# A change to a kernel

A Trainium2 kernel in Tile. Each change is traced through the code before it is run; then its result is given, and at the end why.

## The inputs

From the reference program:

~~~python
kernel_name = 'mk_adaln_attn_ffn_d1_seqx_r4_c226a1'
~~~

The reference program's inputs, by name, type and shape:

~~~text
x: float32 [8, 512, 256]
cond_1024: float32 [8, 256]
L0_cond_gate_w: float32 [768, 4]
L0_cond_gate_b: float32 [4]
L0_cond_time_w: float32 [256, 8]
L0_cond_time_b: float32 [8]
L0_cond_ew1: float32 [4, 256, 1024]
L0_cond_eb1: float32 [4, 1024]
L0_cond_ew2: float32 [4, 1024, 256]
L0_cond_eb2: float32 [4, 256]
L0_cond_sw1: float32 [256, 1024]
L0_cond_sb1: float32 [1024]
L0_cond_sw2: float32 [1024, 256]
L0_cond_sb2: float32 [256]
L0_attn_Wq: float32 [256, 512]
L0_attn_Wk: float32 [256, 512]
L0_attn_Wv: float32 [256, 512]
L0_attn_betas: float32 [1, 8, 1, 64]
L0_attn_Wo: float32 [512, 256]
L0_cond2_w_q: float32 [256, 256]
L0_cond2_b_q: float32 [256]
L0_cond2_w_k: float32 [256, 256]
L0_cond2_b_k: float32 [256]
L0_cond2_w_v: float32 [256, 256]
L0_cond2_b_v: float32 [256]
L0_cond2_w_o: float32 [256, 256]
L0_cond2_b_o: float32 [256]
L0_cond2_w_f1: float32 [256, 1024]
L0_cond2_b_f1: float32 [1024]
L0_cond2_w_f2: float32 [1024, 256]
L0_cond2_b_f2: float32 [256]
L0_cond2_w_ada: float32 [256, 1536]
L0_cond2_b_ada: float32 [1536]
L0_ffn_wqkv: float32 [2, 256, 1536]
L0_ffn_q_scale: float32 [2, 64]
L0_ffn_k_scale: float32 [2, 64]
L0_ffn_wo: float32 [2, 512, 256]
L0_ffn_ln_g: float32 [2, 256]
L0_ffn_ln_b: float32 [2, 256]
L0_ffn_w1: float32 [2, 256, 1364]
L0_ffn_b1: float32 [2, 1364]
L0_ffn_w2: float32 [2, 682, 256]
L0_ffn_b2: float32 [2, 256]
~~~

## The kernel

This version passes the check below. Parts that the changes do not touch are left out, as marked.

~~~python
import math
from contextlib import ExitStack
import numpy as np
import concourse.bass as bass
import concourse.tile as tile
from concourse import mybir
from concourse.masks import make_identity
from concourse._compat import with_exitstack
F32 = mybir.dt.float32
BF16 = mybir.dt.bfloat16
AF = mybir.ActivationFunctionType
ALU = mybir.AluOpType
AX = mybir.AxisListType
PSUM = bass.MemoryType.PSUM
P = 128
NB, SEQ, DIM = 8, 512, 256
NT = SEQ // P
NE, HID = 4, 1024
TOPK = 2
NFC = HID // P
HEAD, WRIST = SEQ // 3, 2 * (SEQ // 3)
AH, ADK, NSEG = 8, 64, 8
CH, CHD = 16, 16
LH, LDK = 8, 64
GHID = int(DIM * 4 * 2 / 3)
NGC = -(-GHID // P)
TAIL = GHID - (NGC - 1) * P
# ... lines 28 to 35 stand in the diff
BETA_RATIO = _beta(CHD / 2, 0.5) / _beta(DIM / 2, 0.5)
EPS = 1e-7
MAX_TANH = float(np.float32(1.0 - 1e-5))
MAX_LEN = math.atanh(MAX_TANH)
E_ROW = 4 * HID + NFC
C_BF1 = 0
C_LAYER = C_BF1 + NFC
LAYER_COLS = 4 + 2 * NGC
N_COLS = C_LAYER + 2 * LAYER_COLS
class Core:
    def __init__(self, tc):
        self.tc, self.nc = tc, tc.nc
    def mm(self, out, lhsT, rhs, start=True, stop=True):
        self.nc.tensor.matmul(out, lhsT=lhsT, rhs=rhs, start=start, stop=stop)
# ... lines 50 to 56 stand in the diff
        if not hold:
            live += [t for t in [next(tasks, None)] if t is not None]
        if not live:
            return
        said = [(t, next(t, StopIteration)) for t in live]
        live = [t for t, r in said if r is not StopIteration]
        hold = any(r is HOLD for _, r in said)
def persistent(k, pool):
    nc = k.nc
# ... lines 66 to 80 left out
def conditioning(k, A, gate):
    nc, tc = k.nc, k.tc
    k.pick = gate.tile([P, NB, TOPK, 4], F32, name="pick")
    k.erow = gate.tile([P, NB, TOPK], mybir.dt.int32, name="erow")
    k.w5T = gate.tile([NE + 1, NB], F32, name="w5T")
    with tc.tile_pool(name="c0", bufs=1, side="right") as p, tc.tile_pool(
        name="c0ps", bufs=1, space=PSUM
    ) as ps:
# ... lines 89 to 92 left out
        rows = p.tile([1, 3 * NE + 6 * DIM], F32, name="rows0")
# ... lines 94 to 96 left out
        for t, n in (
# ... lines 98 to 101 left out
            (rows, "rows0"),
# ... lines 103 to 115 left out
        for i in range(3):
# ... lines 117 to 120 left out
            k.mm(ada_ps, k.ones[:1, :NB], rows[:, 3 * NE :][:, sl], False, True)
# ... lines 122 to 142 left out
        k.mm(mod_ps[:, :NE], k.ones[:1, :NB], rows[:, :NE], False, True)
        for kc in range(2):
            k.mm(mod_ps[:, NE:], cT[:, 1, kc, :], tw[:, kc, :], kc == 0, False)
        k.mm(mod_ps[:, NE:], k.ones[:1, :NB], rows[:, NE : 3 * NE], False, True)
# ... lines 147 to 149 left out
        nc.vector.scalar_tensor_tensor(
            lg, mod[:, NE : 2 * NE], 1.0, mod[:, :NE], ALU.add, ALU.mult
# ... lines 152 to 155 left out
        sc = p.tile([NB, NE], F32, name="sc")
        nc.scalar.activation(sc, lg, AF.Exp, bias=st[:, 0:1])
        nc.vector.reduce_sum(st[:, 1:2], sc, AX.X)
        nc.vector.reciprocal(st[:, 2:3], st[:, 1:2])
        nc.vector.tensor_scalar_mul(sc, sc, st[:, 2:3])
        rank = p.tile([NB, NE], F32, name="rank")
        beat = p.tile([NB, NE], F32, name="beat")
        nc.vector.tensor_scalar(rank, sc, sc[:, 0:1], None, ALU.is_lt)
        for f in range(1, NE):
            nc.vector.tensor_scalar(beat, sc, sc[:, f : f + 1], None, ALU.is_lt)
            nc.vector.tensor_add(rank, rank, beat)
        for f in range(NE - 1):
            nc.vector.tensor_scalar(
                beat[:, f + 1 :], sc[:, f + 1 :], sc[:, f : f + 1], None, ALU.is_equal
# ... lines 170 to 173 left out
        nc.vector.tensor_scalar(beat, rank, float(TOPK), None, ALU.is_lt)
        nc.vector.tensor_mul(w5[:, :NE], beat, sc)
# ... lines 176 to 183 left out
        for j in range(TOPK):
            w, e = q[:, j, 2:3], q[:, j, 3:4]
            nc.vector.tensor_scalar(beat, rank, float(j), None, ALU.is_equal)
# ... lines 187 to 190 left out
            for i, off in ((0, 2.0), (1, 1.0)):
                nc.vector.tensor_scalar(
                    q[:, j, i : i + 1], e, off, w, ALU.not_equal, ALU.mult
# ... lines 194 to 205 left out
        nc.vector.tensor_scalar(
            k.erow, k.pick[:, :, :, 3], float(P), num[:, NE : NE + 1], ALU.mult, ALU.add
        )
def mixture(k, A, wS, pw, eb2, mask5):
    nc, tc = k.nc, k.tc
    with tc.tile_pool(name="a", bufs=2, side="right") as p, tc.tile_pool(
        name="aps", bufs=1, space=PSUM
    ) as ps:
        ones = p.tile([P, SEQ], F32, name="ones_row", bufs=1)
        nc.gpsimd.memset(ones, 1.0)
        for b in range(NB):
            wR = []
            for j in range(TOPK):
# ... lines 219 to 225 left out
                wR.append(w)
            wm = p.tile([P, TOPK, SEQ], F32, tag="wm", name="wm")
            for j in range(TOPK):
                for i, (lo, hi) in enumerate(((0, HEAD), (HEAD, WRIST), (WRIST, SEQ))):
# ... lines 230 to 232 left out
            xT = p.tile([P, 2, SEQ], F32, tag="xT", name="xT")
            for kc in range(2):
                tp = ps.tile([P, SEQ], F32, tag="tp", name="tp", bufs=1)
# ... lines 236 to 241 left out
            py = [ps.tile([P, SEQ], F32, tag="py", name="py", bufs=4) for _ in range(2)]
            todo = []
            def second(j, fc, hT):
                w2 = (wS if j < 0 else wR[j])[:, 2 * HID : 4 * HID]
                w2 = w2.rearrange("p (f d) -> p f d", f=NFC)
                for oc in range(2):
                    k.mm(
                        py[oc],
                        w2[:, fc, oc * P : (oc + 1) * P],
                        hT,
                        j < 0 and fc == 0,
                        False,
                    )
            for j in range(-1, TOPK):
                w = wS if j < 0 else wR[j]
                w1 = w[:, : 2 * HID].rearrange("p (c f) -> p c f", c=2)
                for fc in range(NFC):
                    ph = ps.tile([P, SEQ], F32, tag="ph", name="ph", bufs=3)
                    hT = p.tile([P, SEQ], F32, tag="hT", name="hT", bufs=4)
                    for kc in range(2):
                        k.mm(ph, w1[:, kc, fc * P : (fc + 1) * P], xT[:, kc, :], kc == 0, kc == 1)
                    nc.scalar.activation(
                        hT, ph, AF.Gelu_apprx_tanh, bias=w[:, 4 * HID + fc : 4 * HID + fc + 1]
# ... lines 265 to 267 left out
                    todo.append((j, fc, hT))
                    if len(todo) > 2:
                        second(*todo.pop(0))
            for t in todo:
                second(*t)
            m5 = p.tile([NE + 1, SEQ], F32, tag="m5", name="m5")
# ... lines 274 to 277 left out
def memory_attention(k, wB, betas):
# ... lines 279 to 284 left out
    with tc.tile_pool(name="b", bufs=2) as p, tc.tile_pool(
        name="bps", bufs=2, space=PSUM
    ) as ps:
        gate = p.tile([P, 2, AH * ADK], F32, name="gate", bufs=1)
        nc.scalar.activation(gate[:, 0, :], betas, AF.Sigmoid)
        nc.vector.tensor_scalar(gate[:, 1, :], gate[:, 0, :], -1.0, 1.0, ALU.mult, ALU.add)
# ... lines 291 to 295 left out
        pr = p.tile([P, AH, P], F32, name="pr", bufs=1)
        nc.gpsimd.memset(pr, 0.0)
# ... lines 298 to 306 left out
        def elu1(src, out):
            e = p.tile([P, SEQ], F32, tag="e", name="e")
            nc.scalar.activation(e, src, AF.Exp)
            nc.gpsimd.tensor_scalar_min(e, e, 1.0)
            nc.vector.scalar_tensor_tensor(out, src, 0.0, e, ALU.max, ALU.add)
        def project(b):
            qT = p.tile([P, np_, SEQ], F32, tag="qT", name="qT", bufs=1)
            kT = p.tile([P, np_, SEQ], F32, tag="kT", name="kT", bufs=1)
            sqT = p.tile([P, np_, SEQ], F32, tag="sqT", name="sqT", bufs=1)
# ... lines 316 to 326 left out
            for pair in range(np_):
                f = slice(pair * P, (pair + 1) * P)
                for w, dst in ((wk, kT), (wq, qT)):
# ... lines 330 to 332 left out
                    if w is wk:
                        skT = p.tile([P, SEQ], F32, tag="skT", name="skT")
                        elu1(pp, skT)
                        todo.append((pair, skT))
# ... lines 337 to 339 left out
                if pair:
                    flip(*todo.pop(0))
            for t in range(NT):
# ... lines 343 to 345 left out
                v2 = pp.rearrange("p (a h d) -> p a h d", a=np_, h=2)
                g2 = gate[:, 0, :].rearrange("p (a h d) -> p a h d", a=np_, h=2)
                for h in range(2):
                    nc.vector.tensor_mul(
                        vg[:, t, :, h * 65 : h * 65 + 64], v2[:, :, h, :], g2[:, :, h, :]
                    )
                nc.vector.tensor_mul(
                    v1[b % 2][:, t, :, :64],
                    pp.rearrange("p (h d) -> p h d", h=AH),
                    gate[:, 1, :].rearrange("p (h d) -> p h d", h=AH),
                )
                if t == 0:
                    flip(*todo.pop(0))
            for s in range(NSEG - 1):
# ... lines 360 to 367 left out
                for rows, o, i in ((slice(0, 64), 0, 0), (slice(64, P), 65, 64)):
                    nc.vector.tensor_add(
                        st[rows, s + 1, :, o : o + 65],
                        st[rows, s, :, o : o + 65],
                        inc[rows, :, i : i + 65],
                    )
            yield
        def attend(b, t):
            qT, kT, sqT = T[b]
            sc = big("sc").rearrange("p (h q) -> p h q", h=2)[:, :, : np_ * 64]
            sc = sc.rearrange("p h (a j) -> p h a j", a=np_)
            for half in range(2):
                s = slice(t * P + 64 * half, t * P + 64 * half + 64)
                for pair in range(np_):
                    for h in range(2):
                        r = slice(64 * h, 64 * h + 64)
                        k.mm(
                            sc[64 * half : 64 * half + 64, h, pair, :],
# ... lines 386 to 398 left out
            nc.vector.tensor_reduce(mx, sc, AX.X, ALU.max)
            sb = p.tile([P, 2, np_, 64], F32, tag="sb", name="sb")
            nc.vector.tensor_sub(sb, sc, mx.unsqueeze(3).to_broadcast([P, 2, np_, 64]))
            pt = pr.rearrange("p (a h) j -> p h a j", h=2)
# ... lines 403 to 419 left out
            for h in range(AH):
                k.tr(tp[:, h, :], pr[:, h, :])
# ... lines 422 to 424 left out
            dot = big("dot").rearrange("p (h j) -> p h j", h=AH)
            for h in range(AH):
                k.mm(dot[:, h, :65], prT[:, h, :], v1[b % 2][:, t, h, :])
            rl = p.tile([P, AH], F32, tag="rl", name="rl")
            nc.vector.reciprocal(rl, dot[:, :, 64])
            d = p.tile([P, AH, 64], F32, tag="d", name="d")
            nc.vector.tensor_mul(
                d, dot[:, :, :64], rl.unsqueeze(2).to_broadcast([P, AH, 64])
# ... lines 433 to 443 left out
            for c in range(4):
                k.mm(o, attT[:, c, :], wo[:, c, :], c == 0, c == 3)
            x = k.X[:, b * NT + t, :]
            nc.vector.tensor_add(x, x, o)
            nc.sync.dma_start(out=k.x1[b, t * P : (t + 1) * P, :], in_=x)
        def tasks():
            for b in range(NB):
                yield project(b)
# ... lines 452 to 464 stand in the diff
    def new(self, n, tag):
        bufs = 1 if n > 3 * NT and tag != "h2" else 2
        return self.pool.tile([P, n], F32, tag=f"{self.name}_{tag}{n}", name=tag, bufs=bufs)
    def inverse(self, n2, tag):
        nc, w = self.k.nc, n2.shape[1]
        c, r = self.new(w, f"{tag}c"), self.new(w, f"{tag}r")
        nc.vector.tensor_scalar_max(c, n2, EPS * EPS)
        if w <= NT:
# ... lines 473 to 479 stand in the diff
        n = self.new(n2.shape[1], f"{tag}n")
        self.k.nc.vector.tensor_mul(n, c, r)
        return n, r
    def shorten(self, n2, by=1.0, tag="sh"):
        _, r = yield from self.inverse(n2, tag)
        self.k.nc.vector.tensor_scalar(r, r, MAX_LEN * by, by, ALU.mult, ALU.min)
        return r
    def log(self, n2):
# ... lines 488 to 508 stand in the diff
    nc, tc = k.nc, k.tc
    D = DIM
    wqkv = wC[:, : 6 * D].rearrange("p (c f) -> p c f", c=2)
    wo = wC[:, 6 * D : 8 * D].rearrange("p (c f) -> p c f", c=2)
    w1 = wC[:, 8 * D : 16 * D].rearrange("p (c f) -> p c f", c=2)
    w2 = wC[:, 16 * D :].rearrange("p (c f) -> p c f", c=NFC)
    b_qkv, b_o, b_f2 = rows[:, : 3 * D], rows[:, 3 * D : 4 * D], rows[:, 4 * D :]
    nq = CH // 4
    with tc.tile_pool(name="c", bufs=1, side="right") as p, tc.tile_pool(
        name="csm", bufs=2, side="right"
    ) as sm, tc.tile_pool(name="cps", bufs=1, space=PSUM) as ps:
        qk_tok = [p.tile([P, 2, NT, 4, 32], F32, name=f"qk_tok{i}") for i in range(2)]
        v_aug = [p.tile([P, NT, 4, 32], F32, name=f"v_aug{i}") for i in range(4)]
        for i, t in enumerate(v_aug):
# ... lines 523 to 528 left out
        S, Q = {}, {}
        norms = {n: Norms(k, sm, n) for n in ("b", "m", "e0", "e1")}
        def bank(name):
            return ps.tile([P, 512], F32, tag="bank", name=name, bufs=7)
        def ada_rows(b, lo, n, tag):
            out = p.tile([P, n, D], F32, tag=tag, name=tag)
            nc.sync.dma_start(
                out=out.rearrange("p n d -> p (n d)"),
                in_=k.ada[b : b + 1, lo * D : (lo + n) * D].to_broadcast([P, n * D]),
# ... lines 538 to 545 stand in the diff
            mv = mv.rearrange("p (t c) -> p t c", t=NT)
            for t in range(NT):
                nc.vector.bn_stats(bn[:, t, :], xs[t])
                nc.vector.bn_aggr(mv[:, t, :], bn[:, t, :])
                if t == 1:
# ... lines 551 to 560 stand in the diff
            nc.vector.tensor_mul(a, a, var)
# ... lines 562 to 580 stand in the diff
            out = p.tile([P, 2, SEQ], F32, tag="vT", name="vT", bufs=2)
            for kc in range(2):
# ... lines 583 to 636 stand in the diff
                    nc.vector.scalar_tensor_tensor(
                        xs[t - 1], u[:, t - 1, :], cb[:, t - 1 : t], xs[t - 1],
                        ALU.mult, ALU.add,
                    )
                if t < NT:
                    nc.scalar.activation(xs[t], xs[t], AF.Copy, scale=e[:, t : t + 1])
                yield
        def tiles(b):
            return [k.X[:, b * NT + t, :] for t in range(NT)]
        def begin(b):
            nm = norms["b"]
            rows = ada_rows(b, 0, 2, "ada_a")
            v = p.tile([P, NT, D], F32, tag="v_b", name="v")
            v2, x2 = yield from modulated(nm, tiles(b), rows[:, 0, :], rows[:, 1, :], v)
            f = yield from nm.shorten(v2)
            vT = yield from flip(v)
            u = p.tile([P, NT, 3 * D], F32, tag="u_b", name="u", bufs=2)
            h2 = nm.new(NT * 48, "h2")
            sq = {}
            halves = [(t, lo, hi) for t in range(NT) for lo, hi in ((0, 512), (512, 768))]
            for i in range(len(halves) + 4):
                if i >= 4 and i % 2 == 0:
                    t = i // 2 - 2
                    nc.vector.reduce_sum(
                        h2[:, t * 48 : (t + 1) * 48],
                        sq.pop(t).rearrange("p (h d) -> p h d", d=CHD),
                        AX.X,
                    )
                if i >= 3 and i % 2 and i // 2 - 1 < NT:
                    t = i // 2 - 1
                    sq[t] = p.tile([P, 3 * D], F32, tag="sq", name="sq")
                    nc.scalar.activation(sq[t], u[:, t, :], AF.Square)
                if 1 <= i <= len(halves):
                    t, lo, hi = halves[i - 1]
                    nc.vector.scalar_tensor_tensor(
                        u[:, t, lo:hi], pp, f[:, t : t + 1], b_qkv[:, lo:hi], ALU.mult, ALU.add
                    )
                if i < len(halves):
                    t, lo, hi = halves[i]
# ... lines 676 to 682 stand in the diff
            c2 = nm.new(NT * 3, "c2")
            nc.vector.tensor_mul(c2, cf, cf)
            h3 = h2.rearrange("p (s h) -> p s h", h=CH)
            wide = lambda a: a.unsqueeze(2).to_broadcast([P, NT * 3, CH])
            nc.vector.tensor_mul(h3, h3, wide(c2))
            yield
            fh = yield from nm.shorten(h2)
            fh3 = fh.rearrange("p (s h) -> p s h", h=CH)
            nc.vector.tensor_mul(fh3, fh3, wide(cf))
            S[b] = dict(u=u, fh=fh, x2=x2)
        def heads(g):
            b, a = divmod(g, nq)
            u = S[b]["u"].rearrange("p t (i h d) -> p i t h d", i=3, d=CHD)
# ... lines 696 to 701 stand in the diff
                    dst[:, :, :, :CHD],
# ... lines 703 to 708 stand in the diff
            for i in range(3):
                if i:
                    dst = p.tile([P, SEQ], F32, tag="qk"[i - 1] + "T", name="qkT", bufs=2)
                    nc.scalar.copy(dst, tps.pop(0))
                    Q[g].append(dst)
                if i < 2:
                    tps.append(bank("qkT"))
                    for t in range(NT):
                        k.tr(
# ... lines 718 to 724 stand in the diff
                for h in range(4):
                    k.mm(
                        oT[32 * h : 32 * h + 32, :],
                        v_aug[g % 4][:, jt, h, :],
                        pts[h // 2][:, h % 2, :],
                        jt == 0,
# ... lines 731 to 739 stand in the diff
                b, a = divmod(g, nq)
                tp = bank("oTok")
# ... lines 742 to 748 stand in the diff
                    S[b]["o"] = p.tile([P, NT, D], F32, tag="o", name="o", bufs=2)
                o = S[b]["o"][:, :, 4 * a * CHD : 4 * (a + 1) * CHD]
                nc.vector.tensor_mul(
                    o.rearrange("p t (h d) -> p t h d", h=4),
                    tp[:, :, :, :CHD],
# ... lines 754 to 760 stand in the diff
                for jt in range(NT):
                    pts, ss = [], []
                    for h in range(4):
                        s = bank("s")
                        r = slice(32 * h, 32 * h + CHD)
                        k.mm(s, kT[r, jt * P : (jt + 1) * P], qT[r, :])
                        ss.append(s)
                    for h in range(4):
                        if h % 2 == 0:
                            pts.append(p.tile([P, 2, SEQ], F32, tag="pt", name="pt", bufs=4))
# ... lines 771 to 774 left out
                    pend.append((g, jt, pts, oT))
                    if len(pend) > 1:
                        values(*pend.pop(0))
                    yield
            values(*pend.pop(0))
            yield
        def middle(b):
            nm, o, x2, xs = norms["m"], S[b]["o"], S[b]["x2"], tiles(b)
            gate = ada_rows(b, 2, 1, "ada_m")[:, 0, :]
            h2 = nm.new(NT * CH, "oh2")
            for t in range(NT + 1):
                if t:
                    nc.vector.reduce_sum(
                        h2[:, (t - 1) * CH : t * CH],
                        sq.rearrange("p (h d) -> p h d", d=CHD),
# ... lines 790 to 796 stand in the diff
            nc.vector.tensor_mul(h2, h2, w)
            nc.vector.tensor_mul(h2, h2, w)
            o2 = nm.new(NT, "o2")
            nc.vector.reduce_sum(o2, h2.rearrange("p (t h) -> p t h", h=CH), AX.X)
            f = yield from nm.shorten(o2)
            w3 = w.rearrange("p (t h) -> p t h", h=CH)
            nc.vector.tensor_mul(w3, w3, f.unsqueeze(2).to_broadcast([P, NT, CH]))
            for i in range(2):
# ... lines 805 to 808 left out
                eng.tensor_mul(o3, o3, w2c.unsqueeze(2).to_broadcast([P, 2 * CH, CHD]))
            yield
            oT = yield from flip(o)
            acc = [nm.new(NT, f"j_{i}") for i in ("u2", "a2", "xa")]
            pps = {}
            def project():
                for t in range(NT):
                    pps[t] = bank("wo")[:, :D]
# ... lines 817 to 824 stand in the diff
            for _ in sums(xs, o, gate, acc, evict, lambda t: t in pps):
                next(pr, None)
                yield
            yield from joined(nm, xs, x2, o, acc)
            waiting.append(b)
        def end(b):
            nm, xs = norms[f"e{b % 2}"], tiles(b)
            rows = ada_rows(b, 3, 2, "ada_e")
            v = p.tile([P, NT, D], F32, tag="v_e", name="v", bufs=2)
            v2, x2 = yield from modulated(nm, xs, rows[:, 0, :], rows[:, 1, :], v)
            f = yield from nm.shorten(v2)
            for t in range(NT):
                nc.scalar.activation(v[:, t, :], v[:, t, :], AF.Copy, scale=f[:, t : t + 1])
            yield
# ... lines 839 to 865 stand in the diff
                    for fc in range(NFC):
                        k.mm(
                            pp, uT[:, fc, t * P : (t + 1) * P], w2[:, fc, :], fc == 0, fc == NFC - 1
                        )
                        if fc == NFC // 2 - 1:
                            yield
# ... lines 872 to 893 stand in the diff
                yield
# ... lines 895 to 918 stand in the diff
    np_ = LH // 2
    I, D = LH * LDK, DIM
    nt = 2 * NB * NT
    with tc.tile_pool(name="d", bufs=1) as p, tc.tile_pool(
        name="dsm", bufs=2
    ) as sm, tc.tile_pool(name="dps", bufs=1, space=PSUM) as ps:
        win32 = p.tile([P, 2 * P], F32, tag="scl", name="win32")
        nc.gpsimd.dma_start(out=win32, in_=A["cst_win"])
# ... lines 927 to 931 left out
        W, S = {}, {}
# ... lines 933 to 937 left out
        def load_attention(l):
            wqkv = p.tile([P, 2, 3 * I], F32, tag="wqkv", name="wqkv", bufs=2)
            nc.sync.dma_start(out=wqkv, in_=A["w_qkv"][l].rearrange("p (c f) -> p c f", c=2))
            wo = p.tile([P, 4, D], F32, tag="wo", name="wo", bufs=2)
            nc.scalar.dma_start(
                out=wo, in_=A["w_d"][l][:, : 4 * D].rearrange("p (c f) -> p c f", c=4)
# ... lines 944 to 952 left out
        def load_ffn(l):
            w1 = p.tile([P, 2, W1_COLS], F32, tag="w1", name="w1")
            w2 = p.tile([P, NGC, D], F32, tag="w2", name="w2w")
            m = 4 * D + 2 * W1_COLS
            nc.sync.dma_start(
                out=w1, in_=A["w_d"][l][:, 4 * D : m].rearrange("p (c f) -> p c f", c=2)
# ... lines 959 to 962 left out
            b2 = p.tile([P, D], F32, tag="b2", name="b2", bufs=2)
            nc.gpsimd.dma_start(out=b2, in_=A["rows_d"][l].to_broadcast([P, D]))
            W["w1", l], W["w2", l], W["b2", l] = w1, w2, b2
        def project(m):
# ... lines 967 to 969 left out
            if t == 0:
                hT = p.tile([P, 2, SEQ + 2], F32, tag="hT", name="hT", bufs=2)
                nc.gpsimd.memset(hT[:, 1, 0:1], 0.0)
                S["hT"] = hT
                S["kT", n] = p.tile([P, np_, SEQ], F32, tag="kT", name="kT", bufs=2)
# ... lines 975 to 985 left out
            for i, o in enumerate((*pqk, pv)):
# ... lines 987 to 996 left out
            heads = lambda a: a.rearrange("p (s h d) -> p s h d", s=2, h=LH)
# ... lines 998 to 1002 left out
            t1, t2, sq = tmp("t1"), tmp("t2"), tmp("sq")
            for i in range(2):
                cs = slice(i * I, (i + 1) * I)
                nc.scalar.copy(qk[:, cs], pqk[i])
                nc.vector.tensor_mul(
                    heads(t1)[:, i],
# ... lines 1009 to 1011 left out
            x, y2 = heads(qk), heads(t2)
            nc.gpsimd.tensor_mul(y2[:, :, :, :h], x[:, :, :, h:], tab(1, 0, h))
            nc.gpsimd.tensor_mul(y2[:, :, :, h:], x[:, :, :, :h], tab(1, h, LDK))
            for i in range(2):
                cs = slice(i * I, (i + 1) * I)
                nc.scalar.activation(sq[:, cs], qk[:, cs], AF.Square)
            nc.scalar.copy(v[:, :, :LDK], pv.rearrange("p (h d) -> p h d", h=LH))
            ss = sm.tile([P, 2 * LH], F32, tag="ss", name="ss")
            nc.vector.reduce_sum(ss, sq.rearrange("p (h d) -> p h d", d=LDK), AX.X)
            nc.vector.tensor_scalar_max(ss, ss, 1e-24)
            rn = sm.tile([P, 2 * LH], F32, tag="rn", name="rn", bufs=4)
            rsqrt(nc, ss, rn, sm.tile([P, 2 * LH], F32, tag="rt", name="rt"))
# ... lines 1024 to 1038 left out
        def attend(m):
# ... lines 1040 to 1044 left out
            pr = p.tile([P, np_, 2, nw * P], F32, tag="pr", name="pr")
            nmx = sm.tile([P, np_, 2], F32, tag="nmx", name="nmx")
            for half in range(2):
                sc = [
                    bank("sc").rearrange("p (a j) -> p a j", a=2)[:, :, : nw * P]
                    for _ in range(2)
                ]
                for h in range(2):
                    k.mm(sc[h], identb, win[:, :, (2 - nw) * P :], True, False)
                for a in range(2):
                    pair = 2 * half + a
                    for h in range(2):
                        r = slice(64 * h, 64 * h + 64)
                        k.mm(
                            sc[h][:, a, :],
# ... lines 1060 to 1065 left out
                for h in range(2):
                    nc.vector.tensor_reduce(nmx[:, pairs, h], sc[h], AX.X, ALU.max, negate=True)
# ... lines 1068 to 1072 left out
                for h in range(2):
                    for a in range(2):
                        pair = 2 * half + a
                        i = 2 * pair + h
                        nc.scalar.activation(
                            pr[:, pair, h, :],
                            sc[h][:, a, :],
# ... lines 1080 to 1085 left out
            flat = pr.rearrange("p a h j -> p (a h j)")
# ... lines 1087 to 1096 left out
            po = [
                bank("o")[:, : 4 * (LDK + 1)].rearrange("p (h d) -> p h d", h=4) for _ in range(2)
# ... lines 1099 to 1118 left out
            oT = p.tile([P, 4, P], F32, tag="oT", name="oT")
            for c in range(4):
                k.tr(tp[:, c * P : (c + 1) * P], o[:, c * P : (c + 1) * P])
            nc.vector.tensor_copy(oT, tp.rearrange("p (c t) -> p c t", c=4))
            yield
            pp = bank("wo")[:, :D]
            for c in range(4):
                k.mm(pp, oT[:, c, :], wo[:, c, :], c == 0, c == 3)
            y = k.X[:, b * NT : (b + 1) * NT, :]
            nc.vector.tensor_add(y[:, t, :], y[:, t, :], pp)
            if t == 0:
                h = S["h", n] = p.tile([P, NT, D], F32, tag="h", name="h", bufs=2)
# ... lines 1131 to 1135 left out
        def ffn(n):
# ... lines 1137 to 1141 left out
            if l == 1:
                x1 = p.tile([P, NT, D], F32, tag="x1", name="x1")
# ... lines 1144 to 1156 left out
            for t in range(NT):
                for o, i in ((h[:, t, :P], y[:, t, :P]), (h[:, t, P:], h[:, t, P:])):
                    nc.vector.tensor_scalar(
                        o, i, mv[:, t, 0:1], rs[:, 1, t : t + 1], ALU.subtract, ALU.mult
                    )
            hT = p.tile([P, 2, SEQ], F32, tag="hnT", name="hnT")
            for kc in range(2):
# ... lines 1164 to 1166 left out
                nc.vector.tensor_scalar(
                    hT[:, kc, :], tp, cols(kc), cols(2 + kc), ALU.mult, ALU.add
# ... lines 1169 to 1171 left out
            g = p.tile([P, NGC, SEQ], F32, tag="g", name="g")
            def gated(pa, pg, c, rows, grows):
                gl = p.tile([P, SEQ], F32, tag="gl", name="gl", bufs=2)
                r = slice(0, rows)
                nc.scalar.activation(gl[r], pg, AF.Gelu, bias=cols(4 + NGC + c, grows))
                nc.vector.scalar_tensor_tensor(
                    g[r, c, :], pa, cols(4 + c, r), gl[r], ALU.add, ALU.mult
# ... lines 1179 to 1193 left out
            for t in range(NT):
                pp = bank("w2")[:, :D]
# ... lines 1196 to 1212 left out
        def advance(fs):
            fs[:] = [f for f in fs if next(f, StopIteration) is not StopIteration]
        for m in range(-ahead, nt + 9):
            if 0 <= m < nt:
                attends.append(attend(m))
            advance(attends)
            if m + ahead < nt:
                projects.append(project(m + ahead))
            advance(projects)
            n, t = divmod(m - 7, NT)
            if t == 0 and 0 <= n < 2 * NB:
                ffns.append(ffn(n))
# ... lines 1225 to 1230 left out
def stack_kernel(ctx: ExitStack, tc: tile.TileContext, A, out: bass.AP):
# ... lines 1232 to 1235 left out
    k.x1 = dram.tile([NB, SEQ, DIM], F32, name="x1d")
    persistent(k, ctx.enter_context(tc.tile_pool(name="keep", bufs=1)))
    load_x(k, A)
    with tc.tile_pool(name="gate", bufs=1) as gate, tc.tile_pool(name="cc", bufs=1) as cc:
        k.ccT = cc.tile([P, NB, 2, SEQ], F32, name="ccT")
        with tc.tile_pool(name="wb", bufs=1) as pb:
            with tc.tile_pool(name="wa", bufs=1, side="right") as pa:
                wS = pa.tile([P, E_ROW], F32, name="wS")
                eb2 = pa.tile([NE + 1, DIM], F32, name="eb2")
                mask5 = pa.tile([NE + 1, SEQ], F32, name="mask5")
                for i, (lo, hi) in enumerate(((0, 2 * HID), (2 * HID, E_ROW))):
                    eng = nc.scalar if i % 2 else nc.sync
                    eng.dma_start(out=wS[:, lo:hi], in_=A["w_s"][:, lo:hi])
                conditioning(k, A, gate)
# ... lines 1250 to 1253 left out
                nc.sync.dma_start(out=wB, in_=A["w_b"])
                nc.gpsimd.dma_start(out=betas, in_=A["betas"].to_broadcast([P, AH * ADK]))
                mixture(k, A, wS, pa, eb2, mask5)
            memory_attention(k, wB, betas)
    with tc.tile_pool(name="wc", bufs=1) as pc:
        wC = pc.tile([P, 24 * DIM], F32, name="wC")
        rows = pc.tile([P, 5 * DIM], F32, name="rows_c")
        nc.gpsimd.dma_start(out=rows, in_=A["rows_c"].to_broadcast([P, 5 * DIM]))
        for i, (lo, hi) in enumerate(((0, 6), (6, 8), (8, 16), (16, 24))):
# ... lines 1263 to 1269 stand in the diff
    c = -(-r // P)
    out = np.zeros((c * P, n), w.dtype)
    out[:r] = w
    return out.reshape(c, P, n).transpose(1, 0, 2).reshape(P, c * n)
def _col(v):
    return _rows(v[:, None])
def _shape_constants():
    f32 = np.float32
    c = {}
    tok = np.arange(SEQ)
    hp = (tok < HEAD) | (tok >= WRIST)
    wp = tok >= HEAD
    g = np.stack([np.full(SEQ, 1 / SEQ), hp / hp.sum(), wp / wp.sum()], -1).astype(f32)
    c["cst_gsum"] = g.reshape(NT, P, 3).transpose(1, 0, 2)
    m = np.ones((NE + 1, SEQ), f32)
# ... lines 1285 to 1293 left out
    sc = ((half + 0.4 * LDK) / (1.4 * LDK)) ** ((t - SEQ // 2) / (P // 2))
    dup = lambda a: np.concatenate([a, a], -1)
    neg = lambda a: np.concatenate([-a, a], -1)
    rot = np.stack(
        [
            np.stack([8.0 * dup(np.cos(fr) * sc), dup(np.cos(fr) / sc)], 1),
            np.stack([8.0 * neg(np.sin(fr) * sc), neg(np.sin(fr) / sc)], 1),
# ... lines 1301 to 1307 left out
def _pack(I):
    f = lambda p, n: I[f"L0_{p}_{n}"]
# ... lines 1310 to 1324 left out
    qkv = lambda s: [f("cond2", f"{s}_{n}") for n in "qkv"]
# ... lines 1326 to 1330 left out
    d["rows_c"] = np.concatenate(qkv("b") + [f("cond2", "b_o"), f("cond2", "b_f2")])[None]
    nl = 2
    def gate(w):
# ... lines 1334 to 1337 left out
    d["w_d"] = np.stack(
        [
            np.concatenate(
                [_rows(f("ffn", "wo")[l]), _rows(gate(f("ffn", "w1")[l])), _rows(f("ffn", "w2")[l])],
# ... lines 1342 to 1364 left out
def kernel(**inputs):
    import concourse.bacc as bacc
    from concourse.bass_utils import run_bass_kernel_spmd
    nc = bacc.Bacc("TRN2", target_bir_lowering=False, num_devices=1)
    arrays, A = {}, {}
    for n, a in _pack({n: np.asarray(v) for n, v in inputs.items()}).items():
        arrays[f"in_{n}_dram"] = a
        A[n] = nc.dram_tensor(
# ... lines 1373 to 1379 stand in the diff
~~~

## The check

Each version is built for the chip and then run in the instruction-level simulator with its race detector on. The run must end, and the outputs must be finite and agree with the reference within bounds. A version can fail by a data race, a semaphore race, a deadlock, NaN or inf, wrong values, a read of memory that it has not written, or a refusal by the build. The simulator fills memory that was never written with NaN and refuses most reads of bytes that still belong to an earlier tile. Tile gives a tile its slot at its first write; tiles of one tag take their slots in the order in which the code first writes them, while other ready work may be reordered; a deadlock over slots is found when the kernel is built. The race detector takes semaphore waits and drains, with what follows from them, as order. Queue order serves between TensorE's matmuls and transposes, except in the row-tile case below; on another engine it does not order a compute instruction's write after an earlier compute instruction's read, whatever the distance. It also counts as data races, when nothing orders them, two engines on one PSUM bank and 32-partition quadrant, reads included; two matmuls from different row tiles of one tiling mode into one bank and quadrant; and two Pool instructions in which different Q7 cores both read or both write the same 16 partitions, the cores being counted from each operand's start partition. A wait on an engine's compute instruction covers its earlier compute instructions. Most reads of SBUF or PSUM bytes last written under another tensor's name are refused, padding included.

## Change 1, to the kernel above

~~~diff
--- before.py
+++ after.py
@@ -28,8 +28,8 @@
 GATE_AT = 64
 W1_COLS = 2 * (NGC - 1) * P + GATE_AT + TAIL
 NEG = -1e30
-BEGIN_AHEAD = 36
-HEADS_AHEAD = 5
+BEGIN_AHEAD = 43
+HEADS_AHEAD = 7
 END_AT = 3
 def _beta(a, b):
     return math.exp(math.lgamma(a) + math.lgamma(b) - math.lgamma(a + b))
@@ -50,7 +50,7 @@
     def tr(self, out, in_):
         n = in_.shape[0]
         self.nc.tensor.transpose(out, in_, self.ident[:n, :n])
-HOLD = "hold"
+HOLD, URGENT, BULK = "hold", "urgent", "bulk"
 def pipeline(tasks):
     tasks, live, hold = iter(tasks), [], False
     while True:
@@ -452,13 +452,26 @@
                 for t in range(NT):
                     yield attend(b, t)
         pipeline(tasks())
-def rsqrt(nc, x, y, t):
+def rsqrt_steps(nc, x, y, t):
     bits = lambda a: a.bitcast(mybir.dt.int32)
     nc.vector.tensor_scalar(bits(y), bits(x), -0.5, float(0x5F3759DF), ALU.mult, ALU.add)
-    for _ in range(3):
+    for i in range(3):
+        if i:
+            yield
         nc.vector.tensor_mul(t, x, y)
         nc.vector.scalar_tensor_tensor(t, t, -0.5, y, ALU.mult, ALU.mult)
         nc.vector.scalar_tensor_tensor(y, t, 1.5, y, ALU.add, ALU.mult)
+def rsqrt(nc, x, y, t):
+    for _ in rsqrt_steps(nc, x, y, t):
+        pass
+def returned(gen):
+    while True:
+        try:
+            next(gen)
+        except StopIteration as end:
+            yield end.value
+            return
+        yield None
 class Norms:
     def __init__(self, k, pool, name):
         self.k, self.pool, self.name = k, pool, name
@@ -473,7 +486,7 @@
             nc.gpsimd.tensor_tensor(r, c, self.k.mhalf.to_broadcast([P, w]), ALU.pow)
             yield
         else:
-            rsqrt(nc, c, r, self.new(w, f"{tag}t"))
+            yield from rsqrt_steps(nc, c, r, self.new(w, f"{tag}t"))
         return c, r
     def length(self, n2, tag):
         c, r = yield from self.inverse(n2, tag)
@@ -488,21 +501,23 @@
         nc, w = self.k.nc, n2.shape[1]
         n, r = yield from self.length(n2, "lg")
         y, y2, a, b, m, s = (self.new(w, f"log{i}") for i in range(6))
+        stt = nc.vector.scalar_tensor_tensor
         nc.vector.tensor_scalar_min(y, n, MAX_TANH)
         nc.scalar.activation(a, y, AF.Ln, bias=1.0, scale=1.0)
         nc.scalar.activation(b, y, AF.Ln, bias=1.0, scale=-1.0)
         nc.vector.tensor_mul(y2, y, y)
-        nc.vector.tensor_scalar(s, y2, 1.0 / 11, 1.0 / 9, ALU.mult, ALU.add)
-        for d in (7, 5, 3, 1):
-            nc.vector.tensor_mul(s, s, y2)
-            nc.vector.tensor_scalar_add(s, s, 1.0 / d)
-        nc.vector.tensor_mul(s, s, y)
         nc.vector.tensor_scalar(m, y, 0.2, None, ALU.is_lt)
+        nc.vector.tensor_scalar_mul(s, y2, 1.0 / 11)
+        stt(s, s, 1.0 / 9, y2, ALU.add, ALU.mult)
+        yield
+        for d in (7, 5, 3):
+            stt(s, s, 1.0 / d, y2, ALU.add, ALU.mult)
+        stt(s, s, 1.0, y, ALU.add, ALU.mult)
         yield
         nc.vector.tensor_sub(a, a, b)
-        nc.vector.scalar_tensor_tensor(s, a, -0.5, s, ALU.mult, ALU.add)
+        stt(s, a, -0.5, s, ALU.mult, ALU.add)
         nc.vector.tensor_mul(s, s, m)
-        nc.vector.scalar_tensor_tensor(s, a, 0.5, s, ALU.mult, ALU.add)
+        stt(s, a, 0.5, s, ALU.mult, ALU.add)
         nc.vector.tensor_mul(s, s, r)
         return s
 def hyperbolic(k, wC, rows):
@@ -538,8 +553,13 @@
             )
             return out
         def square_sum(src, out):
-            junk = p.tile([P, D], F32, tag="junk", name="junk", bufs=2)
+            junk = p.tile([P, D], F32, tag="junk", name="junk")
             nc.scalar.activation(junk, src, AF.Square, accum_out=out)
+        def dot(a, b, out):
+            junk = p.tile([P, D], F32, tag="junkv", name="junkv")
+            nc.vector.scalar_tensor_tensor(
+                junk, a, 1.0, b, ALU.mult, ALU.mult, accum_out=out
+            )
         def modulated(nm, xs, sh, sc, v):
             bn, mv = nm.new(NT * 6, "bn"), nm.new(NT * 2, "mv")
             bn = bn.rearrange("p (t c) -> p t c", t=NT)
@@ -551,10 +571,16 @@
                     yield
             mean, var = mv[:, :, 0], mv[:, :, 1]
             x2 = sm.tile([P, NT], F32, tag=f"{nm.name}_x2", name="x2", bufs=4)
-            nc.vector.tensor_mul(x2, mean, mean)
-            nc.vector.tensor_add(x2, x2, var)
-            nc.vector.tensor_scalar_mul(x2, x2, float(D))
-            g = yield from nm.log(x2)
+            stt = nc.vector.scalar_tensor_tensor
+            stt(x2, mean, float(D), mean, ALU.mult, ALU.mult)
+            stt(x2, var, float(D), x2, ALU.mult, ALU.add)
+            g = None
+            for i, g in enumerate(returned(nm.log(x2))):
+                if i == 2:
+                    for t in range(2):
+                        stt(v[:, t, :], xs[t], mean[:, t : t + 1], sc, ALU.subtract, ALU.mult)
+                if g is None:
+                    yield
             a = nm.new(NT, "ln_a")
             r = nm.new(NT, "ln_r")
             nc.vector.tensor_mul(a, g, g)
@@ -562,19 +588,16 @@
             nc.vector.tensor_scalar_add(a, a, 1e-6)
             nc.gpsimd.tensor_tensor(r, a, k.mhalf.to_broadcast([P, NT]), ALU.pow)
             yield
+            for t in range(2, NT):
+                stt(v[:, t, :], xs[t], mean[:, t : t + 1], sc, ALU.subtract, ALU.mult)
+            yield
             nc.vector.tensor_mul(r, r, g)
             v2 = nm.new(NT, "v2")
-            for t in range(NT + 3):
-                if t >= 3:
-                    square_sum(v[:, t - 3, :], v2[:, t - 3 : t - 2])
-                if 1 <= t <= NT:
-                    nc.gpsimd.tensor_mul(v[:, t - 1, :], v[:, t - 1, :], sc)
-                    nc.gpsimd.tensor_add(v[:, t - 1, :], v[:, t - 1, :], sh)
+            for t in range(NT + 1):
+                if t:
+                    square_sum(v[:, t - 1, :], v2[:, t - 1 : t])
                 if t < NT:
-                    nc.vector.tensor_scalar(
-                        v[:, t, :], xs[t], mean[:, t : t + 1], r[:, t : t + 1],
-                        ALU.subtract, ALU.mult,
-                    )
+                    stt(v[:, t, :], v[:, t, :], r[:, t : t + 1], sh, ALU.mult, ALU.add)
                 yield
             return v2, x2
         def flip(src):
@@ -583,54 +606,60 @@
                 tp = bank("flip")
                 for t in range(NT):
                     k.tr(tp[:, t * P : (t + 1) * P], src[:, t, kc * P : (kc + 1) * P])
-                yield
+                yield URGENT
                 nc.vector.tensor_copy(out[:, kc, :], tp)
             return out
         def sums(xs, u, gate, acc, evict, ready):
             u2, a2, xa = acc
-            for t in range(NT + 2):
-                if t < NT:
-                    while not ready(t):
-                        yield
-                    evict(t)
+            made, left = {}, [NT]
+            def rest():
+                for t in range(NT + 1):
+                    while t < NT and t not in made:
+                        yield BULK
+                    yield BULK
+                    if t:
+                        i = t - 1
+                        dot(u[:, i, :], u[:, i, :], a2[:, i : i + 1])
+                        dot(u[:, i, :], xs[i], xa[:, i : i + 1])
+                        left[0] -= 1
+                    if t < NT:
+                        nc.gpsimd.tensor_mul(u[:, t, :], made[t], gate)
+                        square_sum(made[t], u2[:, t : t + 1])
+            start(rest())
+            for t in range(NT):
+                while not ready(t):
+                    yield URGENT
+                out = p.tile([P, D], F32, tag="u1", name="u1", bufs=3)
+                evict(t, out)
+                made[t] = out
+                yield URGENT
+            while left[0]:
                 yield
-                if t >= 2:
-                    i = t - 2
-                    square_sum(u[:, i, :], a2[:, i : i + 1])
-                    junk = p.tile([P, D], F32, tag="junkv", name="junkv")
-                    nc.vector.scalar_tensor_tensor(
-                        junk, u[:, i, :], 1.0, xs[i], ALU.mult, ALU.mult,
-                        accum_out=xa[:, i : i + 1],
-                    )
-                if 1 <= t <= NT:
-                    i = t - 1
-                    square_sum(u[:, i, :], u2[:, i : i + 1])
-                    nc.gpsimd.tensor_mul(u[:, i, :], u[:, i, :], gate)
-            yield
         def joined(nm, xs, x2, u, acc):
             u2, a2, xa = acc
+            mul, stt = nc.vector.tensor_mul, nc.vector.scalar_tensor_tensor
             f = yield from nm.shorten(u2)
             n3, s, e, cb = (nm.new(NT, f"j_{i}") for i in ("n3", "s", "e", "cb"))
-            nc.vector.tensor_mul(n3, f, f)
-            nc.vector.tensor_mul(n3, n3, a2)
+            mul(n3, f, f)
+            mul(n3, n3, a2)
             n, r = yield from nm.length(n3, "j_l")
             nc.scalar.activation(s, n, AF.Tanh)
-            yield
-            nc.vector.tensor_mul(s, s, r)
-            nc.vector.tensor_mul(s, s, f)
-            nc.vector.tensor_mul(n3, s, s)
-            nc.vector.tensor_mul(n3, n3, a2)
-            nc.vector.tensor_mul(xa, xa, s)
-            nc.vector.tensor_scalar(e, xa, 2.0, 1.0, ALU.mult, ALU.add)
+            mul(f, r, f)
             nc.vector.tensor_scalar(cb, x2, -1.0, 1.0, ALU.mult, ALU.add)
-            nc.vector.tensor_mul(cb, cb, s)
-            nc.vector.tensor_mul(s, x2, n3)
-            nc.vector.tensor_add(s, s, e)
+            yield
+            mul(s, s, f)
+            mul(n3, s, s)
+            mul(n3, n3, a2)
+            stt(e, xa, 2.0, s, ALU.mult, ALU.mult)
+            mul(cb, cb, s)
+            mul(s, x2, n3)
+            yield
+            stt(s, s, 1.0, e, ALU.add, ALU.add)
             nc.vector.tensor_scalar_max(s, s, EPS)
             nc.vector.reciprocal(s, s)
-            nc.vector.tensor_mul(cb, cb, s)
-            nc.vector.tensor_add(e, e, n3)
-            nc.vector.tensor_mul(e, e, s)
+            stt(e, e, 1.0, n3, ALU.add, ALU.add)
+            mul(cb, cb, s)
+            mul(e, e, s)
             yield
             for t in range(NT + 1):
                 if t:
@@ -676,7 +705,7 @@
                     pp = bank("qkv")[:, : hi - lo]
                     for kc in range(2):
                         k.mm(pp, vT[:, kc, t * P : (t + 1) * P], wqkv[:, kc, lo:hi], kc == 0, kc == 1)
-                yield
+                yield URGENT
             u2 = nm.new(NT * 3, "u2")
             nc.vector.reduce_sum(u2, h2.rearrange("p (s h) -> p s h", h=CH), AX.X)
             cf = yield from nm.shorten(u2, BETA_RATIO)
@@ -696,6 +725,7 @@
             fac = S[b]["fh"].rearrange("p (t i h) -> p i t h", t=NT, i=3)
             hs = slice(4 * a, 4 * a + 4)
             tok, aug = qk_tok[g % 2], v_aug[g % 4]
+            yield BULK
             for i, eng in enumerate((nc.vector, nc.gpsimd, nc.gpsimd)):
                 dst = aug if i == 2 else tok[:, i]
                 eng.tensor_mul(
@@ -703,6 +733,7 @@
                     u[:, i, :, hs, :],
                     fac[:, i, :, hs].unsqueeze(3).to_broadcast([P, NT, 4, CHD]),
                 )
+            yield
             yield
             Q[g] = []
             tps = []
@@ -718,7 +749,7 @@
                             tps[-1][:, t * P : (t + 1) * P],
                             tok[:, i, t, :, :].rearrange("p h d -> p (h d)"),
                         )
-                yield
+                yield URGENT
         def attention():
             pend = []
             def values(g, jt, pts, oT):
@@ -731,9 +762,9 @@
                         jt == NT - 1,
                     )
                 if jt == NT - 1:
-                    live.insert(0, finish(g, oT))
+                    start(finish(g, oT))
             def finish(g, oT):
-                yield
+                yield URGENT
                 oS = p.tile([P, SEQ], F32, tag="oS", name="oS", bufs=2)
                 nc.vector.tensor_copy(oS, oT)
                 yield
@@ -742,7 +773,7 @@
                 for t in range(NT):
                     k.tr(tp[:, t * P : (t + 1) * P], oS[:, t * P : (t + 1) * P])
                 tp = tp.rearrange("p (t h d) -> p t h d", t=NT, h=4)
-                yield
+                yield URGENT
                 rl = sm.tile([P, NT, 4], F32, tag="rl", name="rl")
                 nc.vector.reciprocal(rl, tp[:, :, :, CHD])
                 if a == 0:
@@ -754,7 +785,7 @@
                     rl.unsqueeze(3).to_broadcast([P, NT, 4, CHD]),
                 )
                 if a == nq - 1:
-                    live.append(middle(b))
+                    start(middle(b))
             for g in range(NB * nq):
                 qT, kT = Q.pop(g)
                 oT = ps.tile([P, SEQ], F32, tag="oT", name="oT")
@@ -790,7 +821,7 @@
                         AX.X,
                     )
                 if t < NT:
-                    sq = p.tile([P, D], F32, tag="sqm", name="sqm", bufs=2)
+                    sq = p.tile([P, D], F32, tag="sqm", name="sqm")
                     nc.scalar.activation(sq, o[:, t, :], AF.Square)
                 yield
             w = yield from nm.shorten(h2, 1.0 / BETA_RATIO)
@@ -817,8 +848,8 @@
                     for kc in range(2):
                         k.mm(pps[t], oT[:, kc, t * P : (t + 1) * P], wo[:, kc, :], kc == 0, kc == 1)
                     yield
-            def evict(t):
-                nc.vector.tensor_add(o[:, t, :], pps[t], b_o)
+            def evict(t, out):
+                nc.vector.tensor_add(out, pps[t], b_o)
             pr = project()
             next(pr)
             yield
@@ -839,27 +870,32 @@
             vT = yield from flip(v)
             uT = p.tile([P, NFC, SEQ], F32, tag="uT", name="uT")
             sq = p.tile([P, SEQ], F32, tag="sqs", name="sqs")
-            pps, sqs, f2 = {}, {}, {}
+            pps, sqs, f2, made, summed = {}, {}, {}, [], []
             acc = [nm.new(NT, f"j_{i}") for i in ("u2", "a2", "xa")]
             def f1():
-                for fc in range(NFC + 2):
-                    if fc >= 2:
-                        if fc > 2:
-                            nc.gpsimd.tensor_add(sq, sq, sqs.pop(fc - 2))
-                    if 1 <= fc <= NFC:
+                for fc in range(NFC + 1):
+                    if fc:
                         i = fc - 1
                         bias = k.cols[:, C_BF1 + i : C_BF1 + i + 1]
                         nc.vector.tensor_scalar(uT[:, i, :], pps.pop(i), bias, None, ALU.add)
+                        made.append(i)
                     if fc < NFC:
                         pp = pps[fc] = bank("f1")
                         for kc in range(2):
                             k.mm(pp, w1[:, kc, fc * P : (fc + 1) * P], vT[:, kc, :], kc == 0, kc == 1)
-                    yield
-                    if 1 <= fc <= NFC:
-                        i = fc - 1
+                    yield URGENT
+            def squares():
+                for i in range(NFC + 1):
+                    while i < NFC and i not in made:
+                        yield BULK
+                    yield BULK
+                    if i > 1:
+                        nc.gpsimd.tensor_add(sq, sq, sqs.pop(i - 1))
+                    if i < NFC:
                         if i:
-                            sqs[i] = p.tile([P, SEQ], F32, tag="sq1", name="sq1", bufs=3)
+                            sqs[i] = p.tile([P, SEQ], F32, tag="sq1", name="sq1", bufs=2)
                         nc.scalar.activation(sqs[i] if i else sq, uT[:, i, :], AF.Square)
+                summed.append(True)
             def project():
                 for t in range(NT):
                     pp = bank("f2")[:, :D]
@@ -872,22 +908,24 @@
                     f2[t] = pp
                     yield
             gate = ada_rows(b, 5, 1, "ada_g")[:, 0, :]
+            start(squares())
             yield from f1()
             pr = project()
-            next(pr)
-            yield
+            while not summed:
+                next(pr)
+                yield
             n_ps = bank("u_len")[:, :NT]
             for t in range(NT):
                 k.mm(n_ps[:, t : t + 1], sq[:, t * P : (t + 1) * P], ones)
             next(pr)
-            yield
+            yield URGENT
             n2 = nm.new(NT, "f1_2")
             nc.vector.tensor_copy(n2, n_ps)
             next(pr)
             f = yield from nm.shorten(n2)
-            def evict(t):
+            def evict(t, out):
                 nc.vector.scalar_tensor_tensor(
-                    v[:, t, :], f2[t], f[:, t : t + 1], b_f2, ALU.mult, ALU.add
+                    out, f2[t], f[:, t : t + 1], b_f2, ALU.mult, ALU.add
                 )
             for _ in sums(xs, v, gate, acc, evict, lambda t: t in f2):
                 next(pr, None)
@@ -895,24 +933,26 @@
             yield from joined(nm, xs, x2, v, acc)
         n = 8 * nq
         live, waiting = [], []
+        def start(f):
+            live.append([f, None])
         def advance():
-            for f in list(live):
-                if next(f, HOLD) is HOLD:
-                    live.remove(f)
+            for s in sorted(live, key=lambda s: (URGENT, None, BULK).index(s[1])):
+                s[1] = next(s[0], HOLD)
+            live[:] = [s for s in live if s[1] is not HOLD]
         steps = attention()
         for i in range(-BEGIN_AHEAD, NB * n + 2):
             if i >= 0:
                 next(steps, None)
             if (i + BEGIN_AHEAD) % n == 0 and i + BEGIN_AHEAD < NB * n:
-                live.append(begin((i + BEGIN_AHEAD) // n))
+                start(begin((i + BEGIN_AHEAD) // n))
             if (i + HEADS_AHEAD) % 8 == 0 and 0 <= i + HEADS_AHEAD < NB * n:
-                live.append(heads((i + HEADS_AHEAD) // 8))
+                start(heads((i + HEADS_AHEAD) // 8))
             if waiting and (i % n == END_AT or i > (NB - 1) * n):
-                live.append(end(waiting.pop(0)))
+                start(end(waiting.pop(0)))
             advance()
         while live or waiting:
             if waiting:
-                live.append(end(waiting.pop(0)))
+                start(end(waiting.pop(0)))
             advance()
 def windowed(k, A, out):
     nc, tc = k.nc, k.tc
@@ -1263,7 +1303,9 @@
             eng = nc.scalar if i % 2 else nc.sync
             sl = slice(lo * DIM, hi * DIM)
             eng.dma_start(out=wC[:, sl], in_=A["w_c"][:, sl])
-        hyperbolic(k, wC, rows)
+        from concourse.mybir import EngineType as EN
+        with tc.manual_schedule(engines=None):
+            hyperbolic(k, wC, rows)
     windowed(k, A, out)
 def _rows(w):
     r, n = w.shape
@@ -1373,7 +1415,7 @@
             f"in_{n}_dram", a.shape, mybir.dt.from_np(a.dtype), kind="ExternalInput"
         ).ap()
     out = nc.dram_tensor("out_0_dram", (NB, SEQ, DIM), F32, kind="ExternalOutput").ap()
-    with tile.TileContext(nc, schedule_with_timeline_sim=True) as tc:
+    with tile.TileContext(nc) as tc:
         stack_kernel(tc, A, out)
     r = run_bass_kernel_spmd(nc, [arrays], core_ids=[0])
     return r.results[0]["out_0_dram"]
~~~

### Trace

1. The diff in order.
 - BEGIN_AHEAD 36→43, HEADS_AHEAD 5→7: start times of `begin` and `heads`.
 - HOLD gains URGENT and BULK.
 - `rsqrt` becomes the generator `rsqrt_steps` (two yields). `returned` is new, and `inverse` yields from `rsqrt_steps` for wide inputs.
 - `log`: Horner steps fused, one more yield.
 - `square_sum`: tag "junk" at one buffer. `dot`: tag "junkv".
 - `modulated`: v is built by two stt passes on Vector.
 - `flip`: URGENT yields.
 - `sums`: new tag "u1" (3 buffers) and task `rest`.
 - `joined`: fused algebra.
 - `begin`, `heads`, `finish`: priority yields, and `heads` gets two extra yields.
 - `middle`: "sqm" at one buffer, `evict(t, out)`.
 - `end`: `f1` split from `squares`, "sq1" at 2 buffers, `while not summed`.
 - `start`/`advance`: sorted by priority.
 - `hyperbolic` under `tc.manual_schedule(engines=None)`. TileContext loses the timeline option.

2. Algebra. `log` old: s = (…((y2/11+1/9)·y2+1/7)…+1)·y. New: s = y2/11, then (s+1/9)·y2, (s+1/7)·y2, (s+1/5)·y2, (s+1/3)·y2, (s+1)·y. This is the same polynomial. `joined`: with s final, e' = 2·xa·s, denominator s = x2·n3+1+e', then e = (e'+1+n3)·(1/denominator). The old e was 1+2·xa·s, so both agree; `mul(f, r, f)` followed by `mul(s, s, f)` equals s·r·f. `modulated`: ((x−mean)·sc)·(r·g)+sh equals the old ((x−mean)·r)·sc+sh, and x2 = D·mean²+D·var. Values hold.

3. Does `sums` read anything overwritten? `rest` writes `u[:, t, :]` from `made[t]·gate` on Pool and later takes u·u and u·x on Vector. In `middle` u is o, whose transposes precede this in code. In `end` u is v, flipped earlier. All "u1" data are written by `evict` before `made[t] = out`. Closed.

4. Slots of "u1". `evict(t)` falls in step k+t. `rest` first runs at k+1 and reads made[t] at k+2+t. Tile t+3 is first written at k+t+3, after the reads of tile t. For two users at once: `middle(b)` begins at i = 32(b+1)+5 and evicts 12 to 15 steps later, at 17 to 20 past 32(b+1). `end(b-1)` begins at +3 and evicts at about +31 to +35. They are disjoint in the steady state.

5. "sq1" with 2 buffers: at i=2 `sqs.pop(1)` is added before `sqs[2]` is allocated. At i=8 `sqs.pop(7)` is added and nothing is allocated. All of 1 to 7 are summed, then `summed` is set. "sqm" is reduced before the next allocation. The four bare `next(pr)` calls stay within eight yields. These close.

6. Does `heads(4b)` find `S[b]`? Steps of `begin`, counted from its start at i = 32b−43:
 - s0: `if t == 1` yield.
 - s1: pow of `inverse`. s2, s3: the two yields of `log`.
 - s4: after the second pow. s5: after the v tiles 2 and 3.
 - s6..s10: the NT+1 loop. s11: `shorten(v2)`. s12, s13: `flip`.
 - s14..s25: `range(len(halves) + 4)`, 12 trips.
 - s26, s27: `rsqrt_steps` for u2 (width 12 > 4). s28: the plain `yield` after h3.
 - s29, s30: `rsqrt_steps` for h2. s31: `S[b] = …` at i = 32b−12.
 `heads(4b)` starts at i = 32b−7, five steps later. No missing key.

7. Which slots outlive their batch? u_b has two buffers. u(b) is last read by `heads(4b+3)` near 32b+18, and u(b+2) is first written near 32b+36. "x2" has 4 buffers: x2(b+4) is written at 32b+86, after `middle(b)` ends near 32b+67. Both close.

8. `fh` is the `r` of `inverse`, made by `self.new(w, f"{tag}r")` with w = 192 and tag "sh". `bufs = 1 if n > 3 * NT and tag != "h2" else 2`: 192 > 12 and the tag is "shr", so `b_shr192` has one slot. It is kept in `S[b]` and read by all four `heads` of batch b.
 - Is the last reader ahead of the next writer in code? `begin(b+1)` starts at i = 32b−11. Its s29, where `rsqrt_steps` first writes `bits(y)` of the new fh, falls at i = 32b+18.
 - `heads(4b+3)` starts when (i+7) = 8(4b+3), at i = 32b+17. Its first step there ends at the new `yield BULK`. The muls with `fac` run in its second step, i = 32b+18.
 - Both fall in one `advance`. `begin(b+1)` last gave the plain yield s28, so its key is None. `heads` gave BULK. The sort puts None before BULK, so the new fh is written first in code and the old one read afterwards.
 For b=0: `begin(1)` writes at i=18 and `heads(3)` reads fh(0) at i=18, later in the same pass.

9. What follows on the machine? The first write of fh(b+1) is `nc.vector.tensor_scalar(bits(y), …)`, on Vector. It needs the single slot, released only when every reader of fh(b) is done. One of those is `heads(3)`'s `nc.vector.tensor_mul` (the first entry of the engines tuple), also on Vector and later in code. A scheduler that reorders ready work could issue that mul first. The change wraps this code in `tc.manual_schedule(engines=None)`, which by its name keeps the written order. The Trainium skill, in its PSUM page, says the Vector queue is strict FIFO, so the write at the head would wait for an instruction behind it. How `engines=None` is taken stands in no printed line.

10. With the previous step count `rsqrt` had no yields, `heads` had no BULK delay and a reordering scheduler was on. This change moves all three, so the one-slot tag has no margin left.

11. Operands: the new stt calls are Vector on SBUF, or with one PSUM input in `evict`. Pool takes only SBUF in `made[t]` and `gate`. PSUM tags remain 7+1 banks. No refusal is seen.

12. Ranking: arithmetic, written bytes and operands hold. The one fault found is the slot cycle on `b_shr192` at i=18, met at build if program order is binding. Its only doubt is the meaning of the manual schedule. The forecast is a deadlock.

Verdict before the run: it deadlocks (chance of passing: 24 in 100).

### Result

The version deadlocked.

~~~text
DeadlockException: Deadlock detected!
Tile ada_a_7225 (needed by I-7226, InstDMACopy from kernel.py::550) is waiting for a slot of tag 'ada_a' (without tag= or offset=, a tile's tag is its name) of pool 'c' (bufs=1); all of that tag's slots are held by ada_a_6568.
Tile shr_6508 (needed by I-6511, InstTensorScalarPtr from kernel.py::457) is waiting for a slot of tag 'b_shr192' of pool 'csm' (bufs=1); all of that tag's slots are held by shr_6101.
If the tiles on a line above must be live at the same time, raise bufs= for their tag or give some of them another tag.
  line 1418, in kernel: with tile.TileContext(nc) as tc:
~~~

## Trying a fix

Step 8 found it: `shr_6508` is the new `fh`, the held `shr_6101` the old one, and I-6511 its first write at line 457. The `ada_a` line likely follows from the blocked Vector queue. A second `shr` slot mends it without shifting the pipeline.

~~~diff
--- before.py
+++ after.py
@@ -477,5 +477,5 @@
         self.k, self.pool, self.name = k, pool, name
     def new(self, n, tag):
-        bufs = 1 if n > 3 * NT and tag != "h2" else 2
+        bufs = 1 if n > 3 * NT and tag not in ("h2", "shr") else 2
         return self.pool.tile([P, n], F32, tag=f"{self.name}_{tag}{n}", name=tag, bufs=bufs)
     def inverse(self, n2, tag):
~~~

With two slots, fh(b+2) is first written near 32b+50, well after the reads at 32b+18. `b_shr192` grows by 768 bytes a partition and `m_shr64` by 256. The change had freed 1 KiB net: `junk`, `sqm` and `sq1` lost 4 KiB, `u1` took 3. Space should therefore hold. The written order stays. The main risk is a later fault in `bank` or `u1` that the deadlock hid. Chance of passing: 76 in 100.

The patched version passed the check.

The run confirms that a second slot for `shr` removes the deadlock with the priority sort, the start offsets and `tc.manual_schedule(engines=None)` all kept. The patch cures the fault for the check, though the patched version was not run on a chip. It costs 1 KiB a partition. `m_shr64` gets a second slot too, which no run shows to be needed.

## Why change 1 failed

The deciding rule is Tile's: the release of a tile depends on all its accessors, so a one-slot tag frees its slot only after the last reader. Where the written order binds, a next write coded before that reader waits for an instruction behind it. In the unchanged kernel the read was coded before the write: `heads(3)` read at i = 19, and `fh(1)` was first written at i = 23.

On a chip. The build stops while the instructions are being ordered, so no program exists and nothing reaches a chip.

The trace in hindsight. Step 8 decided it, with the right tag, one slot, both events at 32b+18 and the sort order; its counts hold when recounted. Step 10 misplaces the loss of margin, because it leaves out the start offsets. The old margin was 4 steps. `BEGIN_AHEAD` brings the write 7 steps forward, `HEADS_AHEAD` brings the read only 2 forward, and the `yield BULK` puts the read 1 later. The new yields of `rsqrt_steps` work the other way: they help to make the write 2 steps later within `begin`. That leaves a margin of 0. Step 4's 12 steps to the first eviction of `middle` hold as well: 5 yields for the loop, 2 in `rsqrt_steps`, 1 in `shorten(o2)`, 1 plain, 2 in `flip` and 1 after `next(pr)`. Its starting point rests on left-out lines for the pace of `attention`. Its `k+t` fails for the last tile of `end`: `f2[3]` needs one more `next(pr)`, so `evict(3)` falls at k+4. That only delays the reuse of the slot. Step 9 guessed from the name of `tc.manual_schedule` that the written order is kept, and left the meaning of `engines=None` open. The deadlock shows that the build did not issue the later Vector read first. The patched version passed with that argument kept, so the manual schedule by itself does not stop the build; what the argument does apart from the timing was not tested.

To carry over. When a change moves yields, start offsets or priorities where the written order may bind, find for each tag kept across tasks the step of a tile's last use and of the first write that takes its slot again. With one slot that is the write of the next tile. Each use on the same engine as that write must be coded before that write. If both fall in one `advance`, compare their sort keys and, where these are equal, their places in `live`.
